# A change to a kernel

A Trainium2 kernel in raw Bass. Each change is traced through the code before it is run; then its result is given, and at the end why.

## The inputs

From the reference program:

~~~python
kernel_name = 'mk_seq_preln_d2_jaxref_r4_5b9f25'
~~~

The reference program's inputs, by name, type and shape:

~~~text
L0_attn_x: float32 [2, 2048, 256]
L0_attn_norm_w: float32 [256]
L0_attn_norm_b: float32 [256]
L0_attn_W_in: float32 [256, 1024]
L0_attn_conv_w: float32 [512, 1, 4]
L0_attn_conv_b: float32 [512]
L0_attn_W_x: float32 [512, 96]
L0_attn_W_dt: float32 [64, 512]
L0_attn_b_dt: float32 [512]
L0_attn_A_log: float32 [512, 16]
L0_attn_D: float32 [512]
L0_attn_W_out: float32 [512, 256]
L0_ffn_sim_matrix: float32 [256, 16]
L0_ffn_gates: float32 [16]
L0_ffn_q_proj: float32 [16, 256, 64]
L0_ffn_k_proj: float32 [16, 256, 64]
L0_ffn_v_proj: float32 [16, 256, 64]
L0_ffn_o_proj: float32 [16, 64, 256]
L1_attn_Wq: float32 [256, 256]
L1_attn_bq: float32 [256]
L1_attn_Wk: float32 [64, 256]
L1_attn_bk: float32 [64]
L1_attn_Wv: float32 [64, 256]
L1_attn_bv: float32 [64]
L1_attn_Wo: float32 [256, 256]
L1_attn_bo: float32 [256]
L1_ffn_q_proj_w: float32 [128, 256]
L1_ffn_router_w: float32 [48, 128]
L1_ffn_aux_keys: float32 [1024, 128]
L1_ffn_aux_values: float32 [1024, 256]
L1_ffn_reliability_mask: float32 [1024]
L1_ffn_unc_w1: float32 [64, 256]
L1_ffn_unc_b1: float32 [64]
L1_ffn_unc_w2: float32 [1, 64]
L1_ffn_unc_b2: float32 [1]
L1_ffn_gate_w1: float32 []
L1_ffn_gate_bias: float32 []
~~~

## The kernel

This version passes the check below. Parts that the changes do not touch are left out, as marked.

~~~python
import numpy as np
import concourse.bass as bass
from concourse import mybir
from contextlib import ExitStack
FP32 = mybir.dt.float32
BF16 = mybir.dt.bfloat16
ALU = mybir.AluOpType
ACT = mybir.ActivationFunctionType
AXIS_X = mybir.AxisListType.X
ds = bass.ds
B, L, D = 2, 2048, 256
T = B * L
TILE = 128
NT = T // TILE
CH = 512
TPC = CH // TILE
NCH = T // CH
CPB = L // CH
KD = D // 128
# ... lines 20 to 33 left out
class Scope(ExitStack):
# ... lines 35 to 44 left out
    def clear(self, ahead=None):
        self.nc.all_engine_barrier()
        self.nc.clear_and_free_semaphores(self.sems + (ahead.sems if ahead else []))
# ... lines 48 to 65 left out
def at_least(eng, sem, value):
    if not isinstance(value, int) or value > 0:
        eng.wait_ge(sem, value)
BQ = NS // 4
NDBU = 3
NE, HD = 16, 64
# ... lines 72 to 99 left out
def mamba_front(nc, a, following):
# ... lines 101 to 108 left out
    with Scope(nc, "front") as s:
# ... lines 110 to 141 left out
        with nc.Block() as block:
# ... lines 143 to 314 left out
            def _(act):
                def move_in(c):
                    act.wait_ge(xnT_psum, c + 1)
                    at_least(act, z_psum, (c - 1) * NDI)
                    for k in range(KD):
                        nc.scalar.activation(xnT[:, c % 2, k, :], pT[:, k, :], ACT.Identity, bias=norm_b[:, k:k + 1], scale=norm_w[:, k:k + 1]).then_inc(xnT_ready, 1)
# ... lines 321 to 337 left out
                def softplus(c):
# ... lines 339 to 342 left out
                    for m in range(NDI):
                        act.wait_ge(exp_ready, c * NDI + m + 1)
                        nc.scalar.activation(sp_log[:, m, :], sp_log[:, m, :], ACT.Ln, bias=1.0).then_inc(log_ready, 1)
# ... lines 346 to 352 left out
                for c in range(NCH):
# ... lines 354 to 373 left out
                    for m in range(NDI):
                        act.wait_ge(dt_relu, c * NDI + m + 1)
                        nc.scalar.activation(sp_log[:, m, :], pXZ[:, at_dt(c, m) % RING, :], ACT.Abs, bias=b_dt[:, m:m + 1]).then_inc(dt_read, 1)
# ... lines 377 to 382 left out
            def _(pe):
# ... lines 384 to 390 left out
                def bank_free(n):
# ... lines 392 to 397 left out
                    elif p < NDI:
                        pe.wait_ge(x_moved, p + 1)
                    elif r < NDI:
                        pe.wait_ge(g_ready, c * NDI + r + 1)
                    elif r < 2 * NDI:
# ... lines 403 to 453 left out
def selective_scan(nc, a, p, following):
# ... lines 455 to 462 left out
    with Scope(nc, "scan") as s:
# ... lines 464 to 483 left out
        with nc.Block() as block:
# ... lines 485 to 561 left out
            def _(dve):
                def finish(u):
                    dve.wait_ge(sum_done, (u + 1) * I_UNIT)
                    dve.wait_ge(g_in[u % 2], (u // 2 + 1) * 16)
                    for m in range(NDI):
                        nc.vector.tensor_tensor(g[u % 2][:, m, :], y_acc[:, m, :], g[u % 2][:, m, :], ALU.mult).then_inc(y_ready, 1)
# ... lines 568 to 570 left out
                for k in range(LAST * NDI):
# ... lines 572 to 584 left out
                    if u and k % K_UNIT == FINAL_AT:
                        finish(u - 1)
                finish(UNITS - 1)
# ... lines 588 to 724 left out
def expert_front(nc, a, p, following):
    with Scope(nc, "moe") as s:
# ... lines 727 to 737 left out
        xT = s.sb("xT", [128, 2, KD, CH])
# ... lines 739 to 747 left out
        pX = s.ps("pX", [128, CH])
# ... lines 749 to 768 left out
        with nc.Block() as block:
# ... lines 770 to 827 left out
            def _(dve):
                def add_x(c, j0):
# ... lines 830 to 834 left out
                    for j in (j0, j0 + 1):
                        dve.wait_ge(x1_psum, c * TPC + j + 1)
                        nc.vector.tensor_tensor(x1[:, j, :], pX[:, (j % 2) * D:(j % 2 + 1) * D], xr[:, j, :], ALU.add).then_inc(x1_ready, 1)
# ... lines 838 to 865 left out
                def gate_a(c):
# ... lines 867 to 872 left out
                    for j in range(TPC):
                        nc.vector.scalar_tensor_tensor(logit[:, j, :], pX[:, j * NE:(j + 1) * NE], inv_norm[:, j:j + 1], gate_sig[:], ALU.mult, ALU.subtract).then_inc(lg_read, 1)
# ... lines 875 to 905 left out
                def mix(c, j, e0, e1):
                    first = (c * TPC + j) * NE
                    if j == 0 and e0 == 0:
                        dve.wait_ge(rw_ready, c + 1)
                    for e in range(e0, e1):
# ... lines 911 to 918 left out
                        else:
                            dve.wait_ge(acc_step, first + e - 1)
                            nc.vector.scalar_tensor_tensor(dst, src, rw[:, c % 2, j, e:e + 1], dst, ALU.mult, ALU.add).then_inc(acc_step, 1)
                    if e1 == NE:
                        dve.wait_ge(acc_step, first + NE)
# ... lines 924 to 964 left out
            def _(act):
# ... lines 966 to 971 left out
                def move_in(c):
                    act.wait_ge(xT_psum, c + 1)
                    at_least(act, p_psum, (c - 1) * BANKS)
                    for k in range(KD):
                        nc.scalar.activation(xT[:, c % 2, k, :], pT[:, k, :], ACT.Copy).then_inc(xT_ready, 1)
# ... lines 977 to 984 left out
                def move_rw(c):
                    act.wait_ge(rw_psum, c + 1)
                    at_least(act, rw_out, c * 16)
                    nc.scalar.activation(rwT[:], pX[0:TPC * NE, D:D + 128], ACT.Copy).then_inc(rwT_ready, 1)
# ... lines 989 to 1003 left out
            def _(pe):
                def head_x(c, j0):
# ... lines 1006 to 1013 left out
                    for j in (j0, j0 + 1):
                        for m in range(NDI):
                            last = nc.tensor.matmul(pX[:, (j % 2) * D:(j % 2 + 1) * D], yT[:, m, j * 128:(j + 1) * 128], w_out[:, m, :], start=(m == 0), stop=(m == NDI - 1))
# ... lines 1017 to 1024 left out
                def logits(c):
                    pe.wait_ge(xT_ready, (c + 1) * KD)
                    pe.wait_ge(x1_ready, (c + 1) * TPC)
                    for j in range(TPC):
                        for k in range(KD):
                            last = nc.tensor.matmul(pX[:, j * NE:(j + 1) * NE], xT[:, c % 2, k, j * 128:(j + 1) * 128], sim[:, k, :], start=(k == 0), stop=(k == KD - 1))
                    last.then_inc(lg_psum, 1)
                def products(c, j, p0, p1):
                    for pr in range(p0, p1):
                        n = c * BANKS + j * PAIRS + pr
                        at_least(pe, acc_step, 2 * (n - NP + 1))
                        for k in range(KD):
                            last = nc.tensor.matmul(pP[:, n % NP, 0:2 * QKV], xT[:, c % 2, k, j * 128:(j + 1) * 128], w_qkv[:, k, pr * 2 * QKV:(pr + 1) * 2 * QKV], start=(k == 0), stop=(k == KD - 1))
# ... lines 1038 to 1044 left out
                def turn_rw(c):
                    pe.wait_ge(rw_ready, c + 1)
                    nc.tensor.transpose(pX[0:TPC * NE, D:D + 128], rw[:, c % 2, :, :].rearrange("p j e -> p (j e)"), ident[:]).then_inc(rw_psum, 1)
# ... lines 1048 to 1081 left out
def causal_attention(nc, a, p, following):
# ... lines 1083 to 1091 left out
    with Scope(nc, "causal") as s:
# ... lines 1093 to 1113 left out
        with nc.Block() as block:
# ... lines 1115 to 1192 left out
            def _(act):
                def exponent(u):
# ... lines 1195 to 1197 left out
                    nc.scalar.activation(probs[:, u % 2, 0:n], pS[:, 0:n], ACT.Exp, bias=nmax[:, u:u + 1], scale=SCALE, accum_out=ssum[:, u:u + 1]).then_inc(exp_done, 1)
# ... lines 1199 to 1212 left out
            def _(pe):
                def scores(u):
                    b, qt = divmod(u, QT)
                    if qt == 0:
                        pe.wait_ge(qk_in[b], 64)
                    at_least(pe, exp_done, u)
                    n = (qt + 1) * 128
                    for kc in range(GROUPS[u]):
                        k0, w, h = kc * CH, min(CH, n - kc * CH), kc % 2 * HD
                        last = nc.tensor.matmul(pS[:, k0:k0 + w], qT[h:h + HD, b, qt * 128:(qt + 1) * 128], kT[h:h + HD, b, kc // 2 * CH:kc // 2 * CH + w], start=True, stop=True)
                    last.then_inc(s_psum, 1)
# ... lines 1224 to 1252 left out
                scores(0)
                pe.wait_ge(ident_in, 16)
                for u in range(UNITS):
                    if u + 1 < UNITS:
                        scores(u + 1)
# ... lines 1258 to 1267 left out
QC = L // CH
# ... lines 1269 to 1288 left out
def load_attn_k(sp, a, bg, par, tile, rows, k0, n, sem):
    b, g = bg // NKV, bg % NKV
    for row, part in rows:
        src = a["k_parts"][part, ds(g * HW, HW), ds(b * L + k0, n)]
        sp.dma_start(tile[row:row + HW, par, 0:n], src).then_inc(sem[par], 16)
def load_attn_v(sp, a, p, bg, par):
    b, g = bg // NKV, bg % NKV
    src = a["v1"].rearrange("(n p) d -> p n d", p=128)[:, ds(b * KT, KT), ds(g * HW, HW)]
    sp.dma_start(p.v[:, par, :, 0:HW], src).then_inc(p.v_in[par], 16)
def load_attn_q(sp, a, p, bg, qc, rows):
    b, g = bg // NKV, bg % NKV
    for row, part in rows:
        src = a["q_parts"][part, ds(g * G * HW, G * HW), ds(b * L + qc * CH, CH)].rearrange("(h r) t -> r h t", h=G)
        sp.dma_start(p.q[row:row + HW, qc, :, :], src).then_inc(p.q_in[qc], 16)
def clear_attention_ahead(nc, pool, p, turn):
# ... lines 1304 to 1308 left out
    elif turn == 1:
        nc.gpsimd.memset(p.q[PEAK:128, :, :, :].bitcast(FP32), 0.0).then_inc(p.q_clear, 1)
        pool.wait_ge(p.q_clear, 1)
    elif turn == 2:
# ... lines 1313 to 1332 left out
def rotary_front(nc, a, p, following):
    with Scope(nc, "rot") as s:
# ... lines 1335 to 1338 left out
        xT = s.sb("xT", [128, 2, KD, CH])
# ... lines 1340 to 1352 left out
        with nc.Block() as block:
# ... lines 1354 to 1394 left out
            def _(dve):
# ... lines 1396 to 1420 left out
                for c in range(NCH):
                    ahead = c + 1 < NCH
                    turn(c, 0)
                    if ahead:
# ... lines 1425 to 1429 left out
                    if ahead:
# ... lines 1431 to 1446 left out
            def _(act):
                def move_in(c):
                    act.wait_ge(xT_psum, c + 1)
                    at_least(act, v_psum, c - 1)
                    for k in range(KD):
                        nc.scalar.activation(xT[:, c % 2, k, :], pT[:, k, :], ACT.Copy).then_inc(xT_ready, 1)
# ... lines 1453 to 1477 left out
            def _(pe):
# ... lines 1479 to 1485 left out
                def project(c, n):
                    m, w = divmod(n, 2)
                    r = ROWS[m]
                    if n == 0:
                        pe.wait_ge(xT_ready, (c + 1) * KD)
                    at_least(pe, turned, c * NE_ + n - 3)
                    for k in range(KD):
                        ins = nc.tensor.matmul(pP[0:r, (c * NE_ + n) % 4, :], w_qk[:, k, w * W + m * 128:w * W + m * 128 + r], xT[:, c % 2, k, :], start=(k == 0), stop=(k == KD - 1))
                    ins.then_inc(p_psum, 1)
                def values(c):
                    at_least(pe, v_ready, c * TPC)
                    for j in range(TPC):
                        for k in range(KD):
                            ins = nc.tensor.matmul(pV[:, j * KVD:(j + 1) * KVD], xT[:, c % 2, k, j * 128:(j + 1) * 128], w_v[:, k, :], start=(k == 0), stop=(k == KD - 1))
# ... lines 1500 to 1503 left out
                for c in range(NCH):
                    for n in range(4):
                        project(c, n)
                    if c + 1 < NCH:
                        transposes(c + 1)
                    for n in range(4, NE_):
                        project(c, n)
# ... lines 1511 to 1514 left out
BOT, RD, NK, TOP, UH = 128, 48, 1024, 8, 64
HIGH = 64
def lookup_ahead(nc):
# ... lines 1518 to 1522 left out
    s.w_u1, s.b_u1, s.w_u2 = s.sb("w_u1", [128, KD, UH]), s.sb("b_u1", [UH, 1]), s.sb("w_u2", [UH, 1])
# ... lines 1524 to 1529 left out
def load_lookup_x(sp, a, p, c):
    ctx_view, x2_view = (a[n].rearrange("(n p) d -> p n d", p=128) for n in ("ctx", "x2"))
    sp.dma_start(p.ctx[:], ctx_view[:, ds(c * TPC, TPC), :]).then_inc(p.c_in, 16)
    sp.dma_start(p.x2[:], x2_view[:, ds(c * TPC, TPC), :]).then_inc(p.c_in, 16)
def load_lookup_ahead(sp, a, p):
# ... lines 1535 to 1543 left out
    for dst, src in ((p.w_u1[:], two("w_u1")), (p.b_u1[:], a["b_u1"]), (p.w_u2[:], a["w_u2"]),
# ... lines 1545 to 1547 left out
def full_attention(nc, a, p, following):
# ... lines 1549 to 1567 left out
    def gone(item, start, end):
        return (start and item[0] == "out") or (end and item[0] == "row" and item[1] < G - 1)
# ... lines 1570 to 1575 left out
    with Scope(nc, "attn") as s:
# ... lines 1577 to 1597 left out
        def every_bg(eng, body):
            def both(pair, first, last):
                for par in range(2):
                    body(pair * 2 + par, pair, par, first and par == 0, last and par == 1)
            both(0, True, False)
            with eng.Fori(1, NB // 2 - 1) as pair:
                both(pair, False, False)
            both(NB // 2 - 1, False, True)
        with nc.Block() as block:
            @block.sync
            def _(sp):
                def store(u_end, bg, qc):
                    b, g = bg // NKV, bg % NKV
                    sp.wait_ge(ctx_ready, u_end)
                    sp.dma_start(ctx_view[:, ds(b * KT + qc * 4, 4), ds(g * G * HW, G * HW)], ctx[:].rearrange("p j h d -> p j (h d)")).then_inc(ctx_out, 16)
# ... lines 1613 to 1616 left out
                def body(bg, pair, par, first, last):
                    for qc in range(QC):
                        u = bg * QC + qc
                        if not (first and qc == 0):
                            sp.wait_ge(e_psum, u * E_UNIT)
                        if not (last and qc >= QC - 2):
                            load_attn_q(sp, a, p, bg if qc < QC - 2 else bg + 1, (qc + 2) % QC, Q_ROWS)
                        if qc == 0 and not last:
                            load_attn_k(sp, a, bg + 1, 1 - par, k_exp, K_LOW, 0, L, kexp_in)
                            load_attn_k(sp, a, bg + 1, 1 - par, k_max, K_MAX, HALF, HALF, kmax_in)
                            load_attn_k(sp, a, bg + 1, 1 - par, k_exp, K_HIGH, 0, L, kexp_in)
                            at_least(sp, pv_done, u * KT)
                            load_attn_v(sp, a, p, bg + 1, 1 - par)
                        if last and qc == 1:
                            sp.wait_ge(ctx_out, 16 * (u - 1))
                            load_lookup_x(sp, a, following, 0)
                        if not (first and qc == 0):
                            store(u, bg if qc else bg - 1, qc - 1 if qc else QC - 1)
                    if last:
                        store(NB * QC, bg, QC - 1)
                every_bg(sp, body)
# ... lines 1638 to 1660 left out
            def _(act):
                def move_row(u, qc, h):
                    act.wait_ge(row_psum, u * G + h + 1)
                    nc.scalar.activation(q[PEAK:PEAK + PARTS, qc, h, :], pE[PEAK:PEAK + PARTS, h if isinstance(u, int) and u == 0 and h < G - 1 else bank(("row", h)), :], ACT.Copy).then_inc(row_moved, 1)
# ... lines 1665 to 1674 left out
                def body(bg, pair, par, first, last):
                    for qc in range(QC):
                        u = bg * QC + qc
                        start, end = first and qc == 0, last and qc == QC - 1
                        for kt in range(KT):
                            for item in step_items(kt):
                                if gone(item, start, end):
                                    continue
                                if item[0] == "e":
                                    h = item[1] % G
                                    act.wait_ge(e_psum, u * E_UNIT + item[1] + 1)
                                    if h == 0:
                                        at_least(act, pv_done, u * KT + kt - 3)
                                    nc.scalar.activation(probs[:, kt % 4, h, :], pE[:, bank(item), :], ACT.Exp, scale=SCALE).then_inc(exp_done, 1)
                                elif item[0] == "row":
                                    move_row(of_unit(item, u), qc if item[1] == G - 1 else (qc + 1) % QC, item[1])
                                else:
                                    move_out(u - 1, bank(item))
                            if kt == LAG - 1 and not start:
                                move_sums(u - 1)
                    if last:
                        move_sums(NB * QC - 1)
                        move_out(NB * QC - 1, 0)
                every_bg(act, body)
            @block.vector
            def _(dve):
# ... lines 1701 to 1719 left out
                def body(bg, pair, par, first, last):
                    for qc in range(QC):
                        u = bg * QC + qc
                        start, end = first and qc == 0, last and qc == QC - 1
                        for kt in range(KT):
                            if kt == OUT_KT + 1 and not start:
                                take_out(u - 1)
                            if not end:
                                take_max(2 * kt, u + 1)
                                take_max(2 * kt + 1, u + 1)
                    if last:
                        take_out(NB * QC - 1)
                every_bg(dve, body)
            @block.tensor
            def _(pe):
                def bank_free(item, u, start, end):
                    p = UNIT.index(item) - EB
                    prior, v = (UNIT[p], u) if p >= 0 else (UNIT[p + P_UNIT], u - 1)
                    if (start and p < 0) or gone(prior, start and p >= 0, end and p >= 0):
# ... lines 1739 to 1741 left out
                    elif prior[0] == "row":
# ... lines 1743 to 1777 left out
                def body(bg, pair, par, first, last):
                    for qc in range(QC):
                        u = bg * QC + qc
                        start, end = first and qc == 0, last and qc == QC - 1
                        npar, nqc = par if qc < QC - 1 else 1 - par, (qc + 1) % QC
                        def take(item):
                            if gone(item, start, end):
                                return
                            bank_free(item, u, start, end)
# ... lines 1787 to 1791 left out
                            elif item[0] == "row":
# ... lines 1793 to 1795 left out
                        def both_maxima(kt):
                            if kt == 0:
                                pe.wait_ge(q_in[nqc], (bg + (1 if qc < QC - 1 else 2)) * 16 * len(Q_ROWS))
                                if qc == QC - 1:
                                    pe.wait_ge(kmax_in[npar], (pair + (1 if par == 0 else 2)) * 16 * len(K_MAX))
                                    pe.wait_ge(kexp_in[npar], (pair + (1 if par == 0 else 2)) * 16 * (len(K_LOW) + len(K_HIGH)))
                            maxima(2 * kt, u + 1, nqc, npar)
                            maxima(2 * kt + 1, u + 1, nqc, npar)
                        for kt in range(KT):
# ... lines 1805 to 1807 left out
                            if not end:
# ... lines 1809 to 1816 left out
                            if kt == LAG:
                                pe.wait_ge(v_in[par], (pair + 1) * 16)
                            if kt >= LAG:
                                sums(u, kt - LAG, par)
                        if end:
# ... lines 1822 to 1825 left out
                every_bg(pe, body)
        s.clear(p)
def key_lookup(nc, a, p):
    KV = NK // 128
    GONE = -3.0e38
    with Scope(nc, "look") as s:
        ident, w_o, b_o, w_q, w_r, keysT, values = p.ident, p.w_o, p.b_o, p.w_q, p.w_r, p.keysT, p.values
        w_u1, b_u1, w_u2, scalars, rk, ctx, x2 = p.w_u1, p.b_u1, p.w_u2, p.scalars, p.rk, p.ctx, p.x2
        ones, mhalf = s.sb("ones", [128, 128]), s.sb("mhalf", [128, TPC])
        rq, rq_one = s.sb("rq", [128, 2, CH]), s.sb("rq_one", [128, 1])
        ctxT, xT = s.sb("ctxT", [128, KD, CH]), s.sb("xT", [128, KD, CH])
        x3, xh = s.sb("x3", [128, TPC, D]), s.sb("xh", [128, TPC, D])
        st, var, rstd = s.sb("st", [128, TPC, 8]), s.sb("var", [128, TPC]), s.sb("rstd", [128, TPC])
        query, h1 = s.sb("query", [BOT, CH]), s.sb("h1", [UH, CH])
        top, ntop = s.sb("top", [128, 2, TOP]), s.sb("ntop", [128, 2])
        top8, ntop8, e8, w8 = s.sb("top8", [128, 2, TOP]), s.sb("ntop8", [128, 2]), s.sb("e8", [128, 2, TOP]), s.sb("w8", [128, 2, TOP])
        sum8, inv8 = s.sb("sum8", [128, 2]), s.sb("inv8", [128, 2])
        slot = s.sb("slot", [128, 1])
        place = s.sb("place", [128, 2, TOP], mybir.dt.uint32)
        rows = s.sb("rows", [128, 2, TOP, D])
# ... lines 1846 to 1849 left out
        spread, learned_all = s.sb("spread", [128, NT]), s.sb("learned_all", [128, NT])
# ... lines 1851 to 1855 left out
        pL, pX = s.ps("pL", [128, CH]), s.ps("pX", [128, CH])
        o_in, q_in, rest_in, c_in = p.o_in, p.q_in, p.rest_in, p.c_in
        dve_sem, const_set, biased, var_ready, rstd_ready = (s.sem(n) for n in ("dve_sem", "const_set", "biased", "var_ready", "rstd_ready"))
        ctx_psum, xh_psum, wt_psum, ctx_moved, xh_moved, wt_moved = (s.sem(n) for n in ("ctx_psum", "xh_psum", "wt_psum", "ctx_moved", "xh_moved", "wt_moved"))
        x3_psum, query_psum, rq_psum, h1_psum, learn_psum = (s.sem(n) for n in ("x3_psum", "query_psum", "rq_psum", "h1_psum", "learn_psum"))
        x3_ready, xh_ready, query_ready, rq_ready, h1_ready = (s.sem(n) for n in ("x3_ready", "xh_ready", "query_ready", "rq_ready", "h1_ready"))
        s_psum, ntop_ready, left_ready, exp_ready, weight_ready, look_psum, look_ready = (s.sem(n) for n in (
            "s_psum", "ntop_ready", "left_ready", "exp_ready", "weight_ready", "look_psum", "look_ready"))
        rk_psum, rk_moved, logv_ready, lsum_ready, lsum_psum, learn_ready, unc_ready, gate_ready, var_all = (s.sem(n) for n in (
            "rk_psum", "rk_moved", "logv_ready", "lsum_ready", "lsum_psum", "learn_ready", "unc_ready", "gate_ready", "var_all"))
        out_ready, winv_ready, sum_kept = s.sem("out_ready"), s.sem("winv_ready"), s.sem("sum_kept")
        top8_ready, ntop8_ready, place_ready, exp8_ready, inv8_ready, w8_ready, prods_ready, rows_summed, slot_ready = (s.sem(n) for n in (
            "top8_ready", "ntop8_ready", "place_ready", "exp8_ready", "inv8_ready", "w8_ready", "prods_ready", "rows_summed", "slot_ready"))
# ... lines 1869 to 1873 left out
        with nc.Block() as block:
# ... lines 1875 to 1886 left out
            def _(pool):
                nc.gpsimd.memset(mhalf[:], -0.5).then_inc(const_set, 1)
                nc.gpsimd.memset(ones[:], 1.0).then_inc(const_set, 1)
                pool.wait_ge(const_set, 2)
                pool.wait_ge(o_in, 16 * O_LOADS)
                def bias(c):
                    pool.wait_ge(c_in, (c + 1) * 32)
                    nc.gpsimd.tensor_tensor(x2[:], x2[:], b_o[:].unsqueeze(1).broadcast_to([128, TPC, D]), ALU.add).then_inc(biased, 1)
                def root(c):
                    pool.wait_ge(var_ready, c + 1)
                    nc.gpsimd.tensor_tensor(rstd[:], var[:], mhalf[:], ALU.pow).then_inc(rstd_ready, 1)
# ... lines 1898 to 1921 stand in the diff
            def _(dve):
                def add(c, hlf):
                    if hlf == 0:
                        dve.wait_ge(biased, c + 1)
                        at_least(dve, sum_kept, c)
                    dve.wait_ge(x3_psum, c * 2 + hlf + 1)
                    for j in (2 * hlf, 2 * hlf + 1):
                        nc.vector.tensor_tensor(x3[:, j, :], pX[:, (j % 2) * D:(j % 2 + 1) * D], x2[:, j, :], ALU.add).then_inc(x3_ready, 1)
                def measure(c, base):
# ... lines 1931 to 1942 left out
                    ch.step(nc.vector.tensor_scalar(var[:], var[:], 1.0 / D, None, ALU.mult))
                    ch.step(nc.vector.scalar_tensor_tensor(spread[:, ds(c * TPC, TPC)], diff, 0.25, var[:], ALU.mult, ALU.add))
                    nc.vector.tensor_scalar(var[:], spread[:, ds(c * TPC, TPC)], EPS, None, ALU.add).then_inc(var_ready, 1)
                    assert ch.n == STAT_MARKS
                def normalize(c):
                    dve.wait_ge(rstd_ready, c + 1)
                    at_least(dve, xh_psum, c)
                    for j in range(TPC):
                        ins = nc.vector.tensor_scalar(xh[:, j, :], x3[:, j, :], st[:, j, 6:7], rstd[:, j:j + 1], ALU.subtract, ALU.mult)
# ... lines 1952 to 1958 stand in the diff
                    at_least(dve, weight_ready, o)
                    dve.wait_ge(s_psum, c * TPC + j + 1)
                    ch.mark(nc.vector.memset(wsum[:, b:b + 1], 0.0))
                    ch.step(nc.vector.max(top[:, b, :], pS[:, 0, :]))
                    nc.vector.tensor_scalar(ntop[:, b:b + 1], top[:, b, 0:1], -1.0, None, ALU.mult).then_inc(ntop_ready, 1)
                    nc.vector.match_replace(out=left[:, b, :], in_to_replace=top[:, b, :], in_values=pS[:, 0, :], imm_value=GONE).then_inc(left_ready, 1)
                    assert ch.n == TILE_MARKS
                def weigh(c, j):
                    o, b = 2 * c + j // 2, j // 2 % 2
# ... lines 1968 to 1971 left out
                    at_least(dve, look_ready, o - 1)
                    nc.vector.reciprocal(winv[:, b:b + 1], wsum[:, b:b + 1]).then_inc(winv_ready, 1)
                def place_top(c, j):
                    o, b = 2 * c + j // 2, j // 2 % 2
                    dve.wait_ge(s_psum, c * TPC + j + 1)
                    nc.vector.memset(slot[:], 0.0).then_inc(slot_ready, 1)
                    nc.vector.max(top8[:, b, :], pS[:, 1, :]).then_inc(top8_ready, 1)
                    dve.wait_ge(top8_ready, o + 1)
                    nc.vector.tensor_scalar(ntop8[:, b:b + 1], top8[:, b, 0:1], -1.0, None, ALU.mult).then_inc(ntop8_ready, 1)
                    nc.vector.max_index(place[:, b, :], top8[:, b, :], pS[:, 1, :]).then_inc(place_ready, 1)
                def weigh_rows(c, j):
                    o, b = 2 * c + j // 2, j // 2 % 2
                    dve.wait_ge(exp8_ready, o + 1)
                    nc.vector.reciprocal(inv8[:, b:b + 1], sum8[:, b:b + 1]).then_inc(inv8_ready, 1)
                    dve.wait_ge(inv8_ready, o + 1)
                    nc.vector.tensor_scalar(w8[:, b, :], e8[:, b, :], inv8[:, b:b + 1], None, ALU.mult).then_inc(w8_ready, 1)
                def sum_rows(c, j):
                    o, b = 2 * c + j // 2, j // 2 % 2
                    dve.wait_ge(prods_ready, o + 1)
                    nc.vector.tensor_reduce(look_all[:, ds(c * TPC + j, 1), :], rows[:, b, :, :].rearrange("p k d -> p d k"), AXIS_X, ALU.add).then_inc(rows_summed, 1)
# ... lines 1992 to 1995 left out
                def gate_input(ch):
                    dve.wait_ge(lsum_psum, 1)
                    ch.step(nc.vector.tensor_scalar(logsum[:], pX[:, 0:1], 1.0 / T, 1e-6, ALU.mult, ALU.add))
# ... lines 1999 to 2003 left out
                def results(c):
                    dve.wait_ge(look_ready, (c + 1) * TPC // 2)
                    dve.wait_ge(rows_summed, (c + 1) * TPC // 2)
# ... lines 2007 to 2011 left out
                        nc.vector.scalar_tensor_tensor(result[:, c % 4, j, :], look_all[:, n, :], gate[:, n:n + 1], sum_all[:, n, :], ALU.mult, ALU.add).then_inc(out_ready, 1)
                dve.wait_ge(o_in, 16 * O_LOADS)
                nc.vector.tensor_tensor(rq_one[:], ident[:, RD:RD + 1], ident[:, HIGH + RD:HIGH + RD + 1], ALU.add).then_inc(one_set, 1)
                marks = 0
                add(0, 0)
                add(0, 1)
                measure(0, marks)
                marks += STAT_MARKS
                normalize(0)
# ... lines 2021 to 2049 stand in the diff
                with dve.Fori(1, NCH - 1) as c:
                    body(c, False, True, marks + (c - 1) * PER)
                marks += (NCH - 2) * PER
                last = NCH - 1
                ch = Chain(dve, dve_sem, marks)
# ... lines 2055 to 2074 stand in the diff
                results(last)
            @block.scalar
            def _(act):
                def move(arrived, moved, n, dst):
                    act.wait_ge(arrived, n + 1)
                    for k in range(2):
                        ins = nc.scalar.activation(dst(k), pT[:, k, :], ACT.Copy)
                    ins.then_inc(moved, 1)
                def move_ctx(c):
                    move(ctx_psum, ctx_moved, c, lambda k: ctxT[:, k, :])
                def move_xh(c):
                    at_least(act, h1_psum, c)
                    move(xh_psum, xh_moved, c, lambda k: xT[:, k, :])
                def move_weights(o):
                    at_least(act, look_psum, o)
                    move(wt_psum, wt_moved, o, lambda k: weightT[:, 4 * k:4 * k + 4, :])
                def move_query(c):
                    act.wait_ge(query_psum, c + 1)
                    nc.scalar.activation(query[:], pX[:], ACT.Copy).then_inc(query_ready, 1)
                def move_rq(c, par):
                    act.wait_ge(rq_psum, c + 1)
                    at_least(act, s_psum, (c - 1) * TPC)
                    nc.scalar.activation(rq[:, par, :], pX[:], ACT.Identity, bias=rq_one[:, 0:1], scale=float(RD) ** -0.5).then_inc(rq_ready, 1)
# ... lines 2098 to 2104 stand in the diff
                    act.wait_ge(left_ready, o + 1)
                    at_least(act, weight_ready, o - 1)
                    nc.scalar.activation(expd[:, b, :], pS[:, 0, :], ACT.Exp, bias=ntop[:, b:b + 1]).then_inc(exp_ready, 1)
                def expo_rows(c, j):
                    o, b = 2 * c + j // 2, j // 2 % 2
                    act.wait_ge(ntop8_ready, o + 1)
                    nc.scalar.activation(e8[:, b, :], top8[:, b, :], ACT.Exp, bias=ntop8[:, b:b + 1], accum_out=sum8[:, b:b + 1]).then_inc(exp8_ready, 1)
                def scale_rows(c, j):
                    o, b = 2 * c + j // 2, j // 2 % 2
                    act.wait_ge(w8_ready, o + 1)
                    act.wait_ge(rows_in[b], (c + 1) * 16 * TOP)
                    for k in range(TOP):
                        ins = nc.scalar.activation(rows[:, b, k, :], rows[:, b, k, :], ACT.Copy, scale=w8[:, b, k:k + 1])
                    ins.then_inc(prods_ready, 1)
                def finish(c, j):
                    o, b = 2 * c + j // 2, j // 2 % 2
                    act.wait_ge(winv_ready, o + 1)
                    act.wait_ge(look_psum, o + 1)
                    nc.scalar.activation(look_all[:, ds(c * TPC + j, 1), :], pL[:, 0:D], ACT.Copy, scale=winv[:, b:b + 1]).then_inc(look_ready, 1)
                move_ctx(0)
                move_xh(0)
                move_query(0)
                act.wait_ge(one_set, 1)
                move_rq(0, 0)
                move_ctx(1)
                act.wait_ge(rest_in, 16 * REST_LOADS)
                hidden(0)
                def body(c, first, ahead, npar):
                    expo(c, 0)
# ... lines 2134 to 2155 stand in the diff
                        body(pair * 2 + 1 + par, False, 2, par)
                body(NCH - 3, False, 2, 0)
                body(NCH - 2, False, 1, 1)
                last = NCH - 1
                act.wait_ge(var_all, 1)
                nc.scalar.activation(logv[:], var_v[:], ACT.Ln, bias=1.0, accum_out=tmp_v[:, 0:1]).then_inc(lsum_ready, 1)
# ... lines 2162 to 2176 stand in the diff
            @block.tensor
            def _(pe):
                def flip(src, arrived):
                    for i in range(8):
                        last = nc.tensor.transpose(pT[:, i // 4, (i % 4) * 128:(i % 4 + 1) * 128], src(i // 4, i % 4), ident[:])
                    last.then_inc(arrived, 1)
                def flip_ctx(c):
                    pe.wait_ge(c_in, (c + 1) * 32)
                    flip(lambda k, j: ctx[:, j, k * 128:(k + 1) * 128], ctx_psum)
                def flip_xh(c):
                    pe.wait_ge(xh_ready, c + 1)
                    flip(lambda k, j: xh[:, j, k * 128:(k + 1) * 128], xh_psum)
                def flip_weights(c, j):
                    o, b = 2 * c + j // 2, j // 2 % 2
                    pe.wait_ge(weight_ready, o + 1)
                    flip(lambda k, i: weight[:, b, (4 * k + i) * 128:(4 * k + i + 1) * 128], wt_psum)
# ... lines 2193 to 2199 stand in the diff
                        for k in range(KD):
                            last = nc.tensor.matmul(pX[:, (j % 2) * D:(j % 2 + 1) * D], ctxT[:, k, j * 128:(j + 1) * 128], w_o[:, k, :], start=(k == 0), stop=(k == KD - 1))
                    last.then_inc(x3_psum, 1)
                def project(c):
                    pe.wait_ge(xh_moved, c + 1)
                    pe.wait_ge(x3_ready, (c + 1) * TPC)
                    for k in range(KD):
                        last = nc.tensor.matmul(pX[:], w_q[:, k, :], xT[:, k, :], start=(k == 0), stop=(k == KD - 1))
                    last.then_inc(query_psum, 1)
                def route(c):
# ... lines 2210 to 2223 stand in the diff
                    if b:
                        at_least(pe, place_ready, o)
                    else:
                        at_least(pe, exp_ready, o)
                        at_least(pe, left_ready, o)
                    for i in range(NK // CH):
                        last = nc.tensor.matmul(pS[:, b, i * CH:(i + 1) * CH], rq[HIGH * i:HIGH * i + RD + 1, cpar, j * 128:(j + 1) * 128], rk[HIGH * i:HIGH * i + RD + 1, :], start=True, stop=True)
                    last.then_inc(s_psum, 1)
                def lookup(c, j):
# ... lines 2233 to 2238 stand in the diff
                pe.wait_ge(o_in, 16 * O_LOADS)
                flip_ctx(0)
                x3_pair(0, 0)
                x3_pair(0, 1)
                pe.wait_ge(x3_ready, TPC)
                pe.wait_ge(q_in, 16 * Q_LOADS)
                for i in range(2):
                    nc.tensor.matmul((pX, pL)[i][:], w_r[:], keysT[:, i * CH:(i + 1) * CH], start=True, stop=True).then_inc(rk_psum, 1)
                flip_xh(0)
                pe.wait_ge(rk_moved, 2)
                project(0)
# ... lines 2250 to 2305 stand in the diff
    a["out"] = out
    for name, shape, dt in (("xr", (T, D), FP32), ("uT", (DI, T), FP32), ("gT", (DI, T), FP32), ("dT", (DI, T), FP32),
                            ("BC", (2 * NS, T), FP32), ("yT", (DI, T), FP32),
                            ("x1", (T, D), FP32), ("rwT", (T // TILE * NE, TILE), FP32), ("qkT", (2 * HD, T), FP32), ("v0", (T, HD), FP32),
                            ("x2", (T, D), FP32), ("q_parts", (3, D, T), BF16), ("k_parts", (3, KVD, T), BF16), ("v1", (T, KVD), FP32),
                            ("ctx", (T, D), FP32)):
        a[name] = nc.dram_tensor(f"mid_{name}", shape, dt, kind="Internal").ap()
    with expert_ahead(nc) as expert:
        with scan_ahead(nc) as scan:
            mamba_front(nc, a, scan)
# ... lines 2316 to 2328 left out
def lay_out(i):
# ... lines 2330 to 2362 left out
    a['w_u1'], a['b_u1'], a['w_u2'] = t(g['f_unc_w1']), g['f_unc_b1'].reshape(64, 1), t(g['f_unc_w2'])
# ... lines 2364 to 2376 left out
~~~

## The check

Each version is built for the chip and then run in the instruction-level simulator with its race detector on. The run must end, and the outputs must be finite and agree with the reference within bounds. A version can fail by a data race, a semaphore race, a deadlock, NaN or inf, wrong values, a read of memory that it has not written, or a refusal by the build. The simulator fills memory that was never written with NaN and refuses most reads of bytes that still belong to an earlier tile. The race detector takes semaphore waits and drains, with what follows from them, as order. Queue order serves between TensorE's matmuls and transposes, except in the row-tile case below; on another engine it does not order a compute instruction's write after an earlier compute instruction's read, whatever the distance. It also counts as data races, when nothing orders them, two engines on one PSUM bank and 32-partition quadrant, reads included; two matmuls from different row tiles of one tiling mode into one bank and quadrant; and two Pool instructions in which different Q7 cores both read or both write the same 16 partitions, the cores being counted from each operand's start partition. A wait on an engine's compute instruction covers its earlier compute instructions. Most reads of SBUF or PSUM bytes last written under another tensor's name are refused, padding included.

## Change 1, to the kernel above

~~~diff
--- before.py
+++ after.py
@@ -1898,24 +1898,26 @@
                 def keep(c):
                     pool.wait_ge(xh_ready, c + 1)
                     nc.gpsimd.tensor_tensor(sum_all[:, c * TPC:(c + 1) * TPC, :], x3[:], xh[:], ALU.add).then_inc(sum_kept, 1)
-                def gather(o):
-                    pool.wait_ge(place_ready, o + 1)
-                    at_least(pool, rows_summed, o - 1)
-                    for k in range(TOP):
+                def gather(o, first, end):
+                    if first == 0:
+                        pool.wait_ge(place_ready, o + 1)
+                        at_least(pool, rows_summed, o - 1)
+                    for k in range(first, end):
                         nc.gpsimd.indirect_dma_start(rows[:, o % 2, k, :], None, a["values"], bass.IndirectOffsetOnAxis(place[:, o % 2, k:k + 1], 0)).then_inc(rows_in[o % 2], 16)
                 bias(0)
                 root(0)
                 bias(1)
                 keep(0)
                 for c in range(NCH):
+                    gather(2 * c, 0, 3)
                     if c + 1 < NCH:
                         root(c + 1)
-                    gather(2 * c)
+                    gather(2 * c, 3, TOP)
                     if c + 1 < NCH:
                         keep(c + 1)
                     if c + 2 < NCH:
                         bias(c + 2)
-                    gather(2 * c + 1)
+                    gather(2 * c + 1, 0, TOP)
             TILE_MARKS = 2
             STAT_MARKS = TPC + 7
             @block.vector
@@ -1952,7 +1954,7 @@
                     ins.then_inc(xh_ready, 1)
                 def learned(c):
                     dve.wait_ge(learn_psum, c + 1)
-                    nc.vector.tensor_scalar(learned_all[:, ds(c * TPC, TPC)], pX[:, 0:TPC], 1.0, None, ALU.mult).then_inc(learn_ready, 1)
+                    nc.vector.tensor_scalar(learned_all[:, ds(c * TPC, TPC)], pL[:, 0:TPC], 1.0, None, ALU.mult).then_inc(learn_ready, 1)
                 def pick(c, j, base):
                     o, b = 2 * c + j // 2, j // 2 % 2
                     ch = Chain(dve, dve_sem, base)
@@ -2021,29 +2023,28 @@
                 for i in range(2):
                     dve.wait_ge(rk_psum, i + 1)
                     nc.vector.tensor_copy(rk[HIGH * i:HIGH * i + RD, :], (pX, pL)[i][HIGH * i:HIGH * i + RD, :]).then_inc(rk_moved, 1)
-                learned(0)
                 def body(c, first, ahead, base):
                     pick(c, 0, base)
                     base = base + TILE_MARKS
                     if ahead:
                         add(c + 1, 0)
+                    learned(c)
+                    place_top(c, 1)
+                    if ahead:
                         add(c + 1, 1)
                         measure(c + 1, base)
                         base = base + STAT_MARKS
-                    place_top(c, 1)
                     weigh(c, 0)
                     if ahead:
                         normalize(c + 1)
+                    weigh_rows(c, 1)
                     if not first:
                         sum_rows(c - 1, 3)
                     pick(c, 2, base)
-                    weigh_rows(c, 1)
                     place_top(c, 3)
                     weigh(c, 2)
+                    weigh_rows(c, 3)
                     sum_rows(c, 1)
-                    weigh_rows(c, 3)
-                    if ahead:
-                        learned(c + 1)
                 PER = STAT_MARKS + 2 * TILE_MARKS
                 body(0, True, True, marks)
                 marks += PER
@@ -2055,20 +2056,21 @@
                 variances(ch)
                 pick(last, 0, marks + ch.n)
                 ch.n += TILE_MARKS
+                learned(last)
                 place_top(last, 1)
                 weigh(last, 0)
+                weigh_rows(last, 1)
+                sum_rows(last - 1, 3)
                 gate_input(ch)
-                sum_rows(last - 1, 3)
                 pick(last, 2, marks + ch.n)
                 ch.n += TILE_MARKS
-                weigh_rows(last, 1)
                 place_top(last, 3)
                 weigh(last, 2)
+                weigh_rows(last, 3)
                 dve.wait_ge(gate_ready, 1)
                 for c in range(NCH // 2):
                     results(c)
                 sum_rows(last, 1)
-                weigh_rows(last, 3)
                 for c in range(NCH // 2, NCH - 1):
                     results(c)
                 sum_rows(last, 3)
@@ -2098,7 +2100,7 @@
                 def hidden(c):
                     act.wait_ge(h1_psum, c + 1)
                     at_least(act, learn_psum, c)
-                    nc.scalar.activation(h1[:], pX[0:UH, :], ACT.Gelu, bias=b_u1[:, 0:1]).then_inc(h1_ready, 1)
+                    nc.scalar.activation(h1[:], pL[0:UH, :], ACT.Gelu, bias=b_u1[:, 0:1]).then_inc(h1_ready, 1)
                 def expo(c, j):
                     o, b = 2 * c + j // 2, j // 2 % 2
                     act.wait_ge(ntop_ready, o + 1)
@@ -2134,22 +2136,23 @@
                     expo_rows(c, 1)
                     if not first:
                         scale_rows(c - 1, 3)
+                        finish(c - 1, 2)
+                    if ahead:
+                        move_xh(c + 1)
                     move_weights(2 * c)
                     if ahead:
-                        move_xh(c + 1)
                         move_query(c + 1)
                     expo(c, 2)
                     if ahead:
                         move_rq(c + 1, npar)
-                    finish(c, 0)
-                    expo_rows(c, 3)
                     if ahead == 2:
                         move_ctx(c + 2)
-                    move_weights(2 * c + 1)
+                    expo_rows(c, 3)
+                    scale_rows(c, 1)
+                    finish(c, 0)
                     if ahead:
                         hidden(c + 1)
-                    scale_rows(c, 1)
-                    finish(c, 2)
+                    move_weights(2 * c + 1)
                 body(0, True, 2, 1)
                 with act.Fori(0, NCH // 2 - 2) as pair:
                     for par in range(2):
@@ -2162,15 +2165,16 @@
                 act.wait_ge(learn_ready, NCH)
                 nc.scalar.activation(gate[:], learned_all[:], ACT.Sigmoid, bias=scalars[:, 0:1]).then_inc(unc_ready, 1)
                 expo(last, 0)
+                expo_rows(last, 1)
                 scale_rows(last - 1, 3)
-                expo_rows(last, 1)
+                finish(last - 1, 2)
                 move_weights(2 * last)
                 act.wait_ge(unc_ready, 2)
                 nc.scalar.activation(gate[:], gate[:], ACT.Sigmoid, bias=scalars[:, 2:3], scale=scalars[:, 1:2]).then_inc(gate_ready, 1)
-                finish(last, 0)
                 expo(last, 2)
                 expo_rows(last, 3)
                 scale_rows(last, 1)
+                finish(last, 0)
                 move_weights(2 * last + 1)
                 finish(last, 2)
                 scale_rows(last, 3)
@@ -2193,7 +2197,6 @@
                 def x3_pair(c, hlf):
                     if hlf == 0:
                         pe.wait_ge(ctx_moved, c + 1)
-                        at_least(pe, learn_ready, c)
                     else:
                         pe.wait_ge(x3_ready, c * TPC + 2)
                     for j in (2 * hlf, 2 * hlf + 1):
@@ -2210,14 +2213,14 @@
                     pe.wait_ge(query_ready, c + 1)
                     nc.tensor.matmul(pX[:], w_r[:], query[:], start=True, stop=True).then_inc(rq_psum, 1)
                 def widen(c):
-                    pe.wait_ge(rq_ready, c + 1)
+                    at_least(pe, look_ready, 2 * c - 1)
                     for k in range(KD):
-                        last = nc.tensor.matmul(pX[0:UH, :], w_u1[:, k, :], xT[:, k, :], start=(k == 0), stop=(k == KD - 1))
+                        last = nc.tensor.matmul(pL[0:UH, :], w_u1[:, k, :], xT[:, k, :], start=(k == 0), stop=(k == KD - 1))
                     last.then_inc(h1_psum, 1)
                 def learn(c):
                     pe.wait_ge(h1_ready, c + 1)
                     for j in range(TPC):
-                        last = nc.tensor.matmul(pX[:, j:j + 1], h1[:, j * 128:(j + 1) * 128], w_u2[:], start=True, stop=True)
+                        last = nc.tensor.matmul(pL[:, j:j + 1], h1[:, j * 128:(j + 1) * 128], w_u2[:], start=True, stop=True)
                     last.then_inc(learn_psum, 1)
                 def scores(c, j, cpar):
                     o, b = 2 * c + j // 2, j % 2
@@ -2233,6 +2236,8 @@
                     o = 2 * c + j // 2
                     pe.wait_ge(wt_moved, o + 1)
                     at_least(pe, look_ready, o)
+                    if j == 2:
+                        pe.wait_ge(learn_ready, min(c + 2, NCH) if isinstance(c, int) else c + 2)
                     for k in range(KV):
                         last = nc.tensor.matmul(pL[:, 0:D], weightT[:, k, :], values[:, k, :], start=(k == 0), stop=(k == KV - 1))
                     last.then_inc(look_psum, 1)
@@ -2250,56 +2255,65 @@
                 route(0)
                 pe.wait_ge(xh_moved, 1)
                 flip_ctx(1)
+                pe.wait_ge(rq_ready, 1)
+                scores(0, 0, 0)
+                x3_pair(1, 0)
+                scores(0, 1, 0)
                 pe.wait_ge(rest_in, 16 * REST_LOADS)
                 widen(0)
-                scores(0, 0, 0)
                 learn(0)
-                x3_pair(1, 0)
-                def body(c, ahead, cpar):
-                    scores(c, 1, cpar)
+                def body(c, first, ahead, cpar):
                     if ahead:
                         x3_pair(c + 1, 1)
                     scores(c, 2, cpar)
-                    if not ahead:
+                    if not first:
+                        lookup(c - 1, 2)
+                    if ahead:
+                        at_least(pe, wt_moved, 2 * c)
+                        if first:
+                            pe.wait_ge(ctx_moved, 2)
+                        flip_xh(c + 1)
+                        pe.wait_ge(xh_moved, c + 2)
+                    else:
+                        pe.wait_ge(wt_moved, 2 * c)
+                    flip_weights(c, 0)
+                    if ahead:
+                        project(c + 1)
+                    else:
                         pe.wait_ge(const_set, 2)
                         pe.wait_ge(lsum_ready, 1)
-                        pe.wait_ge(h1_ready, NCH)
                         nc.tensor.matmul(pX[:, 0:1], ones[:], tmp_v[:, 0:1], start=True, stop=True).then_inc(lsum_psum, 1)
-                    pe.wait_ge(ctx_moved, c + (2 if ahead else 1))
-                    flip_weights(c, 0)
-                    if ahead:
-                        pe.wait_ge(wt_moved, 2 * c + 1)
-                        flip_xh(c + 1)
-                        project(c + 1)
                     scores(c, 3, cpar)
-                    lookup(c, 0)
                     if ahead:
                         route(c + 1)
                     if ahead == 2:
-                        pe.wait_ge(xh_moved, c + 2)
+                        pe.wait_ge(wt_moved, 2 * c + 1)
                         flip_ctx(c + 2)
+                    lookup(c, 0)
+                    if ahead:
+                        pe.wait_ge(rq_ready, c + 2)
+                    if ahead == 2:
+                        x3_pair(c + 2, 0)
                     if ahead:
                         widen(c + 1)
                         scores(c + 1, 0, 1 - cpar)
+                        scores(c + 1, 1, 1 - cpar)
                     if ahead == 2:
                         pe.wait_ge(ctx_moved, c + 3)
-                    elif ahead:
-                        pe.wait_ge(xh_moved, c + 2)
                     else:
                         pe.wait_ge(wt_moved, 2 * c + 1)
                     flip_weights(c, 2)
                     if ahead:
                         learn(c + 1)
-                    if ahead == 2:
-                        x3_pair(c + 2, 0)
-                    lookup(c, 2)
-                body(0, 2, 0)
+                    else:
+                        lookup(c, 2)
+                body(0, True, 2, 0)
                 with pe.Fori(0, NCH // 2 - 2) as pair:
                     for par in range(2):
-                        body(pair * 2 + 1 + par, 2, 1 - par)
-                body(NCH - 3, 2, 1)
-                body(NCH - 2, 1, 0)
-                body(NCH - 1, 0, 1)
+                        body(pair * 2 + 1 + par, False, 2, 1 - par)
+                body(NCH - 3, False, 2, 1)
+                body(NCH - 2, False, 1, 0)
+                body(NCH - 1, False, 0, 1)
         s.clear(p)
 def build_program(nc, inputs, out):
     a = dict(inputs)
~~~

### Trace

1. The hunks in order.
 - Pool: `gather` is split at `first`. Pieces 0..2 go before `root(c + 1)` and 3..7 after it (`place`, `rows`, `rows_in`).
 - DVE: `learned` reads `pL` instead of `pX` and now sits inside `body`. `place_top`, `weigh_rows` and `sum_rows` change position, the last two in the last chunk too.
 - ACT: `hidden` reads `pL`. `finish(c-1, 2)` is deferred a body, and `move_xh`, `move_ctx`, `hidden`, `scale_rows` are reordered.
 - PE: `x3_pair` loses its `learn_ready` wait. `widen` waits on `look_ready` instead of `rq_ready`. `widen` and `learn` write `pL`. `lookup` with j == 2 gains a `learn_ready` wait.
 - PE: the startup and `body` are reordered, with `scores(c+1, 1)` advanced and the `pT` waits changed.

2. Is every overwrite of bank `pL` ordered? The steady PE order is lookup(c-1,2), lookup(c,0), widen(c+1), learn(c+1), lookup(c,2).
 - widen(c+1) waits `look_ready` 2c+1, which is finish(c,0). At c=4 that is 9.
 - learn waits `h1_ready`, so ACT has read the hidden values.
 - lookup(c,2) waits `learn_ready` c+2, the read by learned(c+1). The last call uses min(NCH+1, NCH) = NCH.
 - lookup(c,0) waits `look_ready` 2c, finish(c-1,2).
 - widen(0) has argument -1, hence no wait, but `rk_moved` 2 already covers the DVE read of `pL`.

3. The first body has no lookup(-1,2). Does lookup(0,0), which has no learn wait, overwrite learn(0) before DVE reads it? It waits `wt_moved` 1, reached through flip_weights(0,0) and `weight_ready` 1. DVE produces that in weigh(0,0), after learned(0), and a wait on an engine's compute instruction covers its earlier compute instructions. That path orders the read.

4. Does `pX` miss the removed `at_least(pe, learn_ready, c)`? No learner writes `pX` now. x3_pair(c+2,0) follows `pe.wait_ge(rq_ready, c + 2)`, so move_rq(c+1) has read it. Startup has `rq_ready` 1 before x3_pair(1,0). Half 1 waits `x3_ready` c*TPC+2. project(c+1) waits `x3_ready` (c+2)*TPC. The `ones` matmul follows `rq_ready` NCH from body NCH-2, so losing `h1_ready` opens nothing.

5. `pT` is walked as flip_xh(c+1), flip_weights(c,0), flip_ctx(c+2), flip_weights(c,2).
 - The waits in front are `wt_moved` 2c, `xh_moved` c+2, `wt_moved` 2c+1 and `ctx_moved` c+3, each naming the preceding move.
 - At c=0 the first becomes `ctx_moved` 2, for flip_ctx(1).
 - With ahead 1 the fourth is `wt_moved` 2c+1. In the last body flip_weights(last,0) follows `wt_moved` 2*last.
 - `weightT` is guarded by `look_psum` o, `xT` by `h1_psum` c+1, and `ctxT` by `ctx_psum`, whose flip follows the old x3_pair.

6. Scores. `pS` slot 1 for scores(c+1,1) waits `place_ready` 2c+2, place_top(c,3). Slot 0 waits `exp_ready` and `left_ready` 2c+2. The issue order stays j = 0,1,2,3, so `s_psum` counts still name the right tile. `rq[par]` for c+1 is rewritten after `s_psum` c*TPC, all scores of c-1.

7. The two-deep DVE buffers.
 - place_top(c,1) rewrites `place[0]` after sum_rows(c-1,1), which ended the previous body. Its `prods_ready` follows the complete `rows_in` count, so the gathers have read the indices.
 - place_top(c,3) follows sum_rows(c-1,3) in the same body.
 - weigh_rows(c,1) and (c,3) rewrite `w8` after those same sums.
 - `top8` is rewritten after a wait for `inv8_ready` of the preceding tile. `e8` is rewritten after `ntop8_ready`, which DVE raises after weigh_rows of two tiles before.
 - The last chunk puts sum_rows(last-1,3) before place_top(last,3).

8. Gather counts: 3 + 5 = TOP, so `rows_in[b]` still gains 128 per tile, and the reader waits (c+1)*128. The next tile on that semaphore waits `rows_summed` o-1, so DMAs of two tiles do not mix. The Trainium skill's "DMA: Bandwidth & Descriptors" warns that a partial count proves nothing; only the full total is used here.

9. Could Pool block `root`? gather(2c,0,3) needs place_top(c,1), which DVE now issues before measure(c+1), and `rows_summed` 2c-1 from the previous body. normalize(c+1) then receives `rstd_ready`. No cycle.

10. Deadlock, a middle body c=4.
 - PE scores(4,2) needs pick and expo of tile 8. lookup(3,2) needs `learn_ready` 5, which DVE reaches after add(5,0), fed by x3_pair(5,0) from body 3.
 - ACT scale_rows(3,3) and finish(3,2) then run, move_xh(5) frees PE, and move_weights(8) and move_query(5) follow.
 - DVE pick(4,2) feeds expo(4,2), move_rq(5) and move_ctx(6), hence x3_pair(6,0).
 - place_top(4,3) feeds expo_rows, then scale_rows and finish(4,0), which gives `look_ready` 9 for widen(5).
 - hidden(5) gives learn(5); weigh(4,2) needs `look_ready` 8, already present.
 At c=0, ACT issues move_ctx(1) before hidden(0), matching x3_pair(1,0) before widen(0).

11. The tail. learned(last) precedes the ACT wait `learn_ready` NCH without needing it. The lsum matmul comes after flip_weights(last,0), which needs only weigh(last,0). finish(last-1,2) gives `look_ready` 2*last, enough for lookup(last,0) and weigh(last,2). gate_input, the second sigmoid and the final results follow forward. `Chain` marks keep the order pick, measure, pick, and the last chunk keeps its increments.

12. scores(0,0) and scores(0,1) now precede `pe.wait_ge(rest_in, ...)`. Is anything they read a rest load? `rk` rows 0..47 and 64..111 come from DVE under `rk_moved`. Rows 48 and 112 are also read, and their writer is in left-out lines. If their load counted on `rest_in`, the scores would precede the wait for it. The printed rest tuple names only `w_u1`, `b_u1`, `w_u2` before its cut, so nothing visible shows the fault.

13. Operands: `pL[0:UH, :]` is one bank, 512 fp32, read by ACT; `pL[:, 0:TPC]` is read by DVE. Both are legal, and no Pool instruction touches PSUM. The riskiest printed access is the shared `pL`, closed by `learn_ready` in `lookup` and `look_ready` in `widen`. The residual doubt is rows 48 and 112 of `rk`. The forecast is a pass.

Verdict before the run: it passes the check (chance of passing: 73 in 100).

### Result

The version passed the check. It also gave the right result on a Trainium2 chip.

## Why change 1 passed

A near version deadlocked:

~~~text
DeadlockException: Deadlock detected!
simulate(): machine quiescent with 39 timeline(s) still parked — deadlock:
  core 0 I-38597: parked on SemWait { wait: SyncWait { sync_type: semaphore, id: 134, ant_name: Some("look_out_ready"), wait_mode: sem_ge_imm, wait_value: Some(32), wait_reg: None }, receive_overhead_ns: 0 }
  core 0 I-39471: parked on SemWait { wait: SyncWait { sync_type: semaphore, id: 158, ant_name: Some("look_prods_ready"), wait_mode: sem_ge_imm, wait_value: Some(16), wait_reg: None }, receive_overhead_ns: 7 }
[cut]
~~~

From that version to this one:

~~~diff
--- before.py
+++ after.py
@@ -2238,5 +2238,5 @@
                     at_least(pe, look_ready, o)
                     if j == 2:
-                        pe.wait_ge(learn_ready, c + 2)
+                        pe.wait_ge(learn_ready, min(c + 2, NCH) if isinstance(c, int) else c + 2)
                     for k in range(KV):
                         last = nc.tensor.matmul(pL[:, 0:D], weightT[:, k, :], values[:, k, :], start=(k == 0), stop=(k == KV - 1))
~~~

The riskiest place is the shared bank `pL`: lookups, hidden layer and learned column all use it. `widen` waits with `at_least(pe, look_ready, 2 * c - 1)`, `learn` waits `h1_ready`, every `lookup` waits with `at_least(pe, look_ready, o)`, and `lookup` for j == 2 also waits `learn_ready`. Together with the startup paths of steps 2 and 3 (`rk_moved` 2 and `wt_moved` 1), these order each overwrite after the previous read.

The last of these waits must also be reachable. `T // CH` gives NCH = 8, and `learned` adds 1 per chunk, so `learn_ready` ends at 8. In the last body c is 7. The near version asked there for `c + 2` = 9, which no instruction supplies. `min(c + 2, NCH)` asks for 8, which `learned(last)` gives. For c = 6 both forms ask for 8. The `isinstance` test leaves the loop's register value alone.

The message fits. Without `lookup(last, 2)`, `look_psum` never reaches 16, so ACT stops in `finish(last, 2)`, ahead of `scale_rows(last, 3)`. `sum_rows(last, 3)` therefore parks on `look_prods_ready` at 16. The wait on `look_out_ready` at 32 is likely the store of results, since 8 chunks of 4 give 32. The shown part of the message does not print the `learn_ready` wait. The rule comes from code and message: a wait above a semaphore's total increments never ends.

The trace in hindsight. Step 2 decided it: it covers the `pL` overwrites and evaluates the last call as min(NCH+1, NCH) = NCH, exactly what the near version lacked. It did not state that 9 is unreachable. Steps 10 and 11 support the absence of a cycle.

Step 11 is false in "which needs only weigh(last,0)": `flip_weights(last, 0)` also stands behind `pe.wait_ge(wt_moved, 2 * c)`, 14 here, and behind `lookup(c - 1, 2)`, which waits `learn_ready` 8. Both are met.

Step 12 rested on left-out lines for the writer of `rk` rows 48 and 112. The pass settles that doubt for the simulator's check. The chip's correct result is separate evidence for that run.

To carry over. When a wait naming a later chunk is added to a helper that the last chunk also calls, compute its value there and compare it with the semaphore's total increments. When a PSUM bank gains new users, also follow each overwrite back to the wait covering the previous read.
